# A change to a kernel

A Trainium2 kernel in raw Bass. Each change is traced through the code before it is run; then its result is given, and at the end why.

## The inputs

From the reference program:

~~~python
kernel_name = 'mk_flamingo_gated_d4_seqx_r4_f0add8'
~~~

The reference program's inputs, by name, type and shape:

~~~text
x: float32 [8, 256, 256]
ctx_768: float32 [8, 77, 192]
mask_BxS_bf1: bool [8, 256]
mask_BxS2_bf1: bool [8, 77]
g_xattn: float32 [4]
g_ffn: float32 [4]
L0_xattn_Wq: float32 [256, 128]
L0_xattn_Wk: float32 [192, 128]
L0_xattn_Wv: float32 [192, 256]
L0_xattn_W_film_in: float32 [256, 512]
L0_xattn_b_film_in: float32 [512]
L0_xattn_W_film_out: float32 [256, 512]
L0_xattn_b_film_out: float32 [512]
L0_xattn_g_norm_in: float32 [256]
L0_xattn_b_norm_in: float32 [256]
L0_xattn_g_norm_out: float32 [256]
L0_xattn_b_norm_out: float32 [256]
L0_xattn_g_ffn: float32 [256]
L0_xattn_b_ffn: float32 [256]
L0_xattn_W1: float32 [256, 1024]
L0_xattn_b1: float32 [1024]
L0_xattn_W2: float32 [1024, 256]
L0_xattn_b2: float32 [256]
L0_xattn_log_dt: float32 [256]
L0_xattn_A_re: float32 [256, 64]
L0_xattn_A_im: float32 [256, 64]
L0_xattn_C_re: float32 [256, 64]
L0_xattn_C_im: float32 [256, 64]
L0_xattn_D_skip: float32 [256]
L0_xattn_mod_gate: float32 []
L0_ffn_w_router: float32 [256, 8]
L0_ffn_w1: float32 [8, 256, 1024]
L0_ffn_b1: float32 [8, 1024]
L0_ffn_w2: float32 [8, 1024, 256]
L0_ffn_b2: float32 [8, 256]
L1_xattn_w_q: float32 [256, 1024]
L1_xattn_w_k: float32 [192, 1024]
L1_xattn_w_v: float32 [192, 1024]
L1_xattn_w_out: float32 [1024, 256]
L1_xattn_b_out: float32 [256]
L1_ffn_W1: float32 [8, 256, 1024]
L1_ffn_b1: float32 [8, 1024]
L1_ffn_W2: float32 [8, 1024, 256]
L1_ffn_b2: float32 [8, 256]
L1_ffn_Wr: float32 [256, 8]
L1_ffn_br: float32 [8]
L2_xattn_Wq: float32 [256, 1024]
L2_xattn_Wk: float32 [192, 1024]
L2_xattn_Wv: float32 [192, 1024]
L2_xattn_Wout: float32 [1024, 256]
L2_xattn_bout: float32 [256]
L2_ffn_router_w: float32 [8, 256]
L2_ffn_gate_w: float32 [8, 704, 256]
L2_ffn_up_w: float32 [8, 704, 256]
L2_ffn_down_w: float32 [8, 256, 704]
L3_xattn_Wq: float32 [256, 512]
L3_xattn_Wk: float32 [192, 512]
L3_xattn_Wv: float32 [192, 512]
L3_xattn_Wo: float32 [512, 256]
L3_xattn_bo: float32 [256]
L3_ffn_Wg: float32 [16, 256]
L3_ffn_We_gate: float32 [16, 128, 256]
L3_ffn_We_up: float32 [16, 128, 256]
L3_ffn_We_down: float32 [16, 256, 128]
L3_ffn_Ws_gate: float32 [512, 256]
L3_ffn_Ws_up: float32 [512, 256]
L3_ffn_Ws_down: float32 [256, 512]
L3_ffn_Wsg: float32 [1, 256]
~~~

## The kernel

This version passes the check below. Parts that the changes do not touch are left out, as marked.

~~~python
import math
from contextlib import ExitStack
import concourse.bass as bass
from concourse import mybir
F32 = mybir.dt.float32
F16 = mybir.dt.float16
U32 = mybir.dt.uint32
U8 = mybir.dt.uint8
ALU = mybir.AluOpType
ACT = mybir.ActivationFunctionType
X = mybir.AxisListType.X
P = 128
B, S, D = 8, 256, 256
NT = B * S // P
KD = D // P
G, DV = 77, 192
KC, CP = 2, DV // 2
GA = B * G
EPS = 1e-5
WSCALE = 64.0
INV = 1.0 / WSCALE
# ... lines 22 to 28 left out
CAPACITY = int(1.5 * B * S * 2 / 8)
# ... lines 30 to 41 left out
NRC = 48 + 34
J_X0, J_F0, J_X1, J_X2, J_X3, J_SH, J_E3 = 0, 1, 2, 4, 6, 7, 8
def build(nc, a, out):
    ctx = ExitStack()
    with ctx:
        def sb(name, shape, dt=F32):
            return ctx.enter_context(nc.sbuf_tensor(name, shape, dt))
        def sem(name):
            return ctx.enter_context(nc.semaphore(name))
        x = sb("x_resid", [P, NT, D])
# ... lines 52 to 58 stand in the diff
        wsp = sb("w_split", [P, 2, 2, SLOT], F16)
# ... lines 60 to 66 stand in the diff
        cst = sb("consts", [P, NCST])
# ... lines 68 to 74 stand in the diff
        rstd = sb("rstd", [P, NT])
        sm = sb("small", [P, 8, NT])
        xn = sb("xn", [P, 4, D])
        mk8 = sb("ctx_mask_u8", [P, GA], U8)
        tm8 = sb("text_mask_u8", [P, NT], U8)
        dsk = sb("skip", [P, D // 8])
        tmk = sb("text_mask", [P, NT])
        eps_t = sb("eps", [P, 1])
        spare = sb("credit_dummy", [1, 64])
        fits = sb("fits", [1, 4], U32)
        arena = sb("arena", [P, ARENA])
        ps = ctx.enter_context(nc.psum_tensor("ps", [P, 8, 512], F32))
        kdram = nc.dram_tensor("s4_kernel", [D, KROW, 2], F16, kind="Internal").ap()
        xnd = nc.dram_tensor("normed_rows", [B * S, D], F32, kind="Internal").ap()
        xacc = nc.dram_tensor("residual_rows", [B * S + TROWS, D], F32, kind="Internal").ap()
        wd = [nc.dram_tensor(f"split_experts_{l}", [8, P, (N1[l] + N2[l]) // 2], F32, kind="Internal").ap() for l in range(3)]
        class Area:
            def __init__(self, at=0):
                self.at = at
            def f32(self, *dims):
# ... lines 95 to 97 left out
                assert self.at <= ARENA, self.at
                return shaped(v, dims)
            def f16(self, *dims):
                n = math.prod(dims)
                v = arena[:, self.at:self.at + n // 2].bitcast(F16)
                self.at += n // 2
                assert self.at <= ARENA, self.at
# ... lines 105 to 111 left out
        s_const = sem("const_loaded")
# ... lines 113 to 127 left out
        def credit(name, n):
            s = sem(name)
            credits.append((s, n))
            return s
# ... lines 132 to 134 left out
        def barrier(eng, me, stage):
            eng.drain().then_inc(s_end[me], 1)
            for s in s_end:
                eng.wait_ge(s, stage + 1)
        def slot16(job):
            return wsp[:, job % 2]
        def mm3(out_ap, lhs, rhs, start, stop):
            pe.matmul(out_ap, lhs(0), rhs(0), start=start, stop=False)
            pe.matmul(out_ap, lhs(0), rhs(1), start=False, stop=False)
            return pe.matmul(out_ap, lhs(1), rhs(0), start=False, stop=stop)
# ... lines 145 to 153 left out
        class Norm:
# ... lines 155 to 157 left out
            xn, full, hi = sem("norm_tile_ready"), sem("norm_tile_transposed"), sem("norm_hi_ready")
# ... lines 159 to 184 left out
            def act_stats(self):
                act.wait_ge(self.var, self.rs + 1)
                act.activation(sm[:, 3], sm[:, 2], ACT.Sqrt, bias=eps_t[:, 0:1]).then_inc(self.std, 1)
# ... lines 188 to 190 left out
            def dve_low(self, i):
                for k in range(4):
                    t = 4 * i + k
                    dve.wait_ge(self.hi, self.rt + t + 1)
                    dve.tensor_tensor(xT[:, 1, :, bass.ds(t * P, P)], ps[:, k, 0:D].rearrange("p (c n) -> p c n", c=KD),
                                      xT[:, 0, :, bass.ds(t * P, P)], ALU.subtract).then_inc(self.free, 1)
# ... lines 197 to 236 left out
            def act_tiles(self):
                with act.Fori(0, NT // 4) as i:
                    for k in range(4):
# ... lines 240 to 242 left out
                        act.activation(xT[:, 0, :, bass.ds(t * P, P)], ps[:, k, 0:D].rearrange("p (c n) -> p c n", c=KD),
                                       ACT.Copy).then_inc(self.hi, 1)
# ... lines 245 to 262 left out
        class Route:
# ... lines 264 to 304 left out
            def tiles(self):
# ... lines 306 to 354 left out
                for c in range(4):
                    n = slice(8 * c, 8 * c + 8)
                    hi, lo = (v[:, 4 * c:4 * c + 4, :].rearrange("p t k -> p (t k)").unsqueeze(2)
# ... lines 358 to 424 left out
            def act_part(self):
                ne = 16 if self.layer == 3 else 8
                act.wait_ge(self.arg, self.layer + 1)
                act.activation(self.e[:, :, 0:self.E], self.e[:, :, 0:self.E], ACT.Exp).then_inc(self.ex, 1)
                if self.layer < 3:
                    for t in range(NT):
                        if t % 4 == 0:
                            act.wait_ge(self.s_oh, 4 * self.layer + t // 4 + 1)
                        m = act.activation(self.oh_tok[:, 2 * t:2 * t + 2, :], self.oh_hi[:, 2 * t:2 * t + 2, :], ACT.Copy,
                                           scale=tok1[:, t:t + 1])
                        if t % 4 == 3:
                            m.then_inc(self.s_tk, 1)
            def dve_part(self):
# ... lines 438 to 475 left out
                dve.wait_ge(self.ex, layer + 1)
# ... lines 477 to 511 left out
        class Ffn:
            def __init__(self, name, job, pairs, cols, act_fn, up, down, gated, bias1, b2_row,
                         weight, dst, each=False, area=0, single=False, experts=None, before=None):
# ... lines 515 to 538 left out
            def bank(self, j):
                return 2 * (j % 2) if self.gated else j % 4
# ... lines 541 to 570 left out
            def pe_part(self):
                ex = self.experts
                def begin(i0, off):
                    if ex:
                        pe.wait_ge(ex.s_w1[off], 8 * i0 + 16 + 16 * ex.loads[off])
                        pe.wait_ge(ex.s_w2[off], 8 * i0 + 16 + 16 * ex.loads[off])
                    else:
                        pe.wait_ge(s_w, self.job + i0 + off + 1)
                def up(off, h, g, k, j):
                    return ex.wu(off, h, g, k, j) if ex else self.up(wsp[:, (self.job + off) % 2, h], g, k, j)
                def down(off, h, m, j):
                    return ex.wd(off, h, m, j) if ex else self.down(wsp[0:m, (self.job + off) % 2, h], j)
                def unit_up(i0, off, c, j):
                    n = self.unit(i0, off, c, j)
                    m = self.cols[j]
                    bk = self.bank(j)
                    pe.wait_ge(self.s_h, n + 1)
                    for g in range(2 if self.gated else 1):
                        for k in range(KD):
                            last = mm3(ps[0:m, bk + g, :],
                                       lambda h: up(off, h, g, k, j),
                                       lambda h: xT[:, h, k, bass.ds(c * TOK, TOK)], k == 0, k == KD - 1)
                    last.then_inc(self.s_up, 1)
                def unit_down(i0, off, c, j):
                    n = self.unit(i0, off, c, j)
                    step = (i0 + off) * NCH + c
# ... lines 597 to 602 left out
                        pe.wait_ge(self.s_yfree, (n - self.units if self.each else step) + 1)
                    for q in range(Q):
                        if self.each:
                            o = ps[:, 4 + 2 * (j % 2) + q // 2, (q % 2) * D:(q % 2 + 1) * D]
# ... lines 607 to 613 stand in the diff
                                   first and self.b2_row is None, final)
                    last.then_inc(self.s_hfree, 1)
                def end(i0, off):
                    if ex:
                        pe.drain().then_inc(ex.s_act, ex.NH)
                        pe.drain().then_inc(ex.s_hfree, ex.NH)
                    else:
                        pe.drain().then_inc(s_wfree, 1)
                self.schedule(pe.Fori, unit_up, unit_down, begin, end)
                if ex:
# ... lines 624 to 626 left out
            def act_part(self):
                def unit_up(i0, off, c, j):
                    n = self.unit(i0, off, c, j)
                    m, r, bk = self.cols[j], j % self.R, self.bank(j)
# ... lines 631 to 633 left out
                    if self.bias1 is not None:
                        kw["bias"] = self.experts.bias1(off, j) if self.experts else b1c[:, self.bias1 + j:self.bias1 + j + 1]
                    to = self.hf[0:m, r, :] if self.gated else ps[0:m, bk, :]
                    act.activation(to, ps[0:m, bk, :], self.fn, scale=INV, **kw)\
# ... lines 638 to 640 left out
                    act.activation(self.hh[0:m, r, 0, :], ps[0:m, bk + 1 if self.gated else bk, :], ACT.Copy)\
                        .then_inc(self.s_hhi, 1)
                self.schedule(act.Fori, unit_up, nothing, nothing, nothing)
# ... lines 644 to 671 left out
        class Sorted:
# ... lines 673 to 731 left out
            def bias2(self, k):
                return self.w[0:33, k, self.n1 + 4096:self.n1 + 4352]
# ... lines 734 to 741 left out
            def walk(self, fori, eng):
                NH = self.NH
                def body(i, k, last):
# ... lines 745 to 762 left out
            def added(self, eng):
                for c in range(2):
                    eng.wait_ge(self.s_st[c], 32 * (self.loads[c] + (NTILE + 1 - c) // 2))
            def sp_part(self, sp, hook):
                sp.wait_ge(s_end[2], self.norm.stage)
                sp.dma_start(xacc[0:B * S].rearrange("(t p) d -> p t d", p=P), x[:]).then_inc(s_xac, 16)
                if self.layer == 0:
                    sp.dma_start(xacc[B * S:B * S + TROWS].rearrange("(t p) d -> p t d", p=P), x[:, 0:2, :]).then_inc(s_xac, 16)
# ... lines 771 to 832 left out
        class SortedACT:
            def __init__(self, F):
                self.F, self.slot_weights = F, nothing
            def turn(self, i, k):
                F = self.F
                act.wait_ge(F.s_tf, F.tile(i, k) + 1)
                act.activation(F.xe[:, k, 0, :], ps[:, 6 + k, :], ACT.Copy).then_inc(F.s_th, 1)
            def up(self, i, k, j):
# ... lines 841 to 843 left out
                if F.gated:
                    act.activation(F.hf[0:m, r, :], F.up_out(k, j, 0), F.fn, scale=INV).then_inc(F.s_act, 1)
# ... lines 846 to 850 left out
                act.activation(F.hh[0:m, r, 0, :], F.up_out(k, j, 1 if F.gated else 0), ACT.Copy).then_inc(F.s_hhi, 1)
            def down(self, i, k, j):
                pass
        class SortedDVE:
            def __init__(self, F):
                self.F, self.slot_weights = F, F.route.dve_slot_weights
            def turn(self, i, k):
                F = self.F
                dve.wait_ge(F.s_th, F.tile(i, k) + 1)
                dve.tensor_tensor(F.xe[:, k, 1, :], ps[:, 6 + k, :], F.xe[:, k, 0, :], ALU.subtract).then_inc(F.s_tl, 1)
            def up(self, i, k, j):
# ... lines 862 to 868 left out
                dve.tensor_tensor(F.hh[0:m, r, 1, :], hf, F.hh[0:m, r, 0, :], ALU.subtract).then_inc(F.s_h, 1)
# ... lines 870 to 923 left out
        def fits_of(eng, layer):
            return eng.value_load(fits[0:1, layer:layer + 1], min_val=0, max_val=1)
        class Attn:
            def __init__(self, name, jobq, jobk, inner, dh, layer, merged, before=None):
                self.name, self.jobq, self.jobk = name, jobq, jobk
                self.inner, self.dh, self.layer, self.merged = inner, dh, layer, merged
                self.NC = inner // P
                self.hpc = P // dh
                self.H = inner // dh
                self.scale = dh ** -0.5
                ar = Area()
                self.q = ar.f16(2, self.NC, S)
                self.o = ar.f16(2, self.NC, S)
                if merged:
                    self.k = ar.f16(2, self.NC, GA)
                    self.v = ar.f16(2, 5, inner)
                    self.pr = ar.f32(2, 2, GA)
                    self.G = self.H
                    self.kc = [P] * 4 + [GA - 4 * P]
                    self.NB = 5
                else:
                    self.k = ar.f16(2, self.NC, 2 * G)
                    self.v = ar.f16(2, inner)
                    self.pr = ar.f32(2, 2, 4, G)
                    self.G = self.NC // 2
                    self.NB = 4
                self.hl = ar.f16(2, 2, 2, self.NB * P)
                self.pT = ar.f16(2, 2, self.NB, S)
                self.mx = ar.f32(2, 2, 4)
                self.sm = ar.f32(2, 2, 4)
# ... lines 954 to 960 stand in the diff
                self.s_ex = credit(n + "_exp_done", 2) if merged else sem(n + "_exp_done")
                self.s_p = sem(n + "_norm_ready")
                self.s_hi = sem(n + "_probs_hi")
                self.s_lo = sem(n + "_probs_lo")
                self.s_tr = before.s_tr if before else [sem(f"probs_transposed{k}") for k in range(2)]
                self.tr0 = before.tr0 + 16 * B * before.G if before else 0
                self.s_z = None if merged else sem(n + "_zero_ready")
                self.s_half = sem(n + "_half_done") if merged else None
                self.plan()
            def events(self, T):
                G_, last = self.G, B * self.G
                b, g = divmod(T, G_)
                ev = []
                if 0 <= T - 1 < last:
                    ev.append(("norm",) + divmod(T - 1, G_))
                if T < last:
                    ev.append(("scores", b, g))
                if 0 <= T - 1 < last:
                    ev.append(("low",) + divmod(T - 1, G_))
                if T >= G_ + 3 and T % G_ == 3 % G_:
                    ob = (T - 3) // G_ - 1
                    ev += [("out", ob, 0), ("out", ob, 1)]
                if 0 <= T - 3 < last:
                    pb, pg = divmod(T - 3, G_)
                    ev.append(("pvhalf" if self.merged and pg % 2 == 0 else "pv", pb, pg))
                    if not self.merged and pg % 2 == 1 and pb + 1 < B:
                        ev.append(("v", pb + 1, pg // 2))
                if T < last and b + 1 < B and not self.merged:
                    ev.append(("q", b + 1, g))
                    if g % 2 == 1:
                        ev.append(("k", b + 1, g // 2))
                if T < last and self.merged and g % 2 == 0:
                    if g > 0 and b + 1 < B:
                        ev.append(("q", b + 1, g // 2 - 1))
# ... lines 995 to 1000 stand in the diff
                    self.first = [("kv", 0, e) for e in range(2 * self.NC + 10)]
                else:
                    self.first = [("k", 0, e) for e in range(self.NC // 4)] + \
# ... lines 1004 to 1048 stand in the diff
            def wo(self, h, c):
                at = KD * self.inner + c * D
                return wsp[:, self.jobq % 2, h, at:at + D]
            def koff(self):
                return 2048 if self.jobk == self.jobq else 0
            def wk(self, h, k, c):
                at = self.koff() + k * self.inner + c * P
                return wsp[0:CP, self.jobk % 2, h, at:at + P]
            def wv(self, h, k, c0, n):
                at = self.koff() + KC * self.inner + k * self.inner + c0
                return wsp[0:CP, self.jobk % 2, h, at:at + n]
            def kv_entries(self, i):
                r = []
                if self.merged:
                    for c in range(self.NC):
                        for half in range(2):
                            n0 = half * (GA // 2)
                            def fill(bk, c=c, n0=n0):
                                for k in range(KC):
                                    m = mm3(ps[:, bk, 0:GA // 2], lambda h: self.wk(h, k, c),
                                            lambda h: ctxs[:, h, k, n0:n0 + GA // 2], k == 0, k == KC - 1)
                                return m
                            r.append((fill, [(lambda bk: ps[:, bk, 0:GA // 2],
                                              lambda h, c=c, n0=n0: self.k[:, h, c, n0:n0 + GA // 2], 0.5 * INV)]))
                    for kc, rows in enumerate(self.kc):
                        for half in range(2):
                            def fill(bk, kc=kc, rows=rows, half=half):
                                for k in range(KC):
                                    m = mm3(ps[0:rows, bk, :], lambda h: ctxs[:, h, k, kc * P:kc * P + rows],
                                            lambda h: self.wv(h, k, half * 512, 512), k == 0, k == KC - 1)
# ... lines 1079 to 1096 left out
                for half in range(self.inner // 512):
                    def fill(bk, half=half):
                        for k in range(KC):
                            m = mm3(ps[0:G, bk, :], lambda h: ctxs[:, h, k, bass.ds(i * G, G)],
                                    lambda h: self.wv(h, k, half * 512, 512), k == 0, k == KC - 1)
                        return m
                    r.append((fill, [(lambda bk: ps[0:G, bk, :],
                                      lambda h, half=half: self.v[0:G, h, half * 512:(half + 1) * 512], INV)]))
                return r
            def q_entries(self, i):
                r = []
                for c0 in range(0, self.NC, 2):
                    def fill(bk, c0=c0):
                        for c in range(2):
                            for k in range(KD):
                                m = mm3(ps[:, bk, c * S:(c + 1) * S], lambda h: self.wq(h, k, c0 + c),
                                        lambda h: xT[:, h, k, bass.ds(i * S, S)], k == 0, k == KD - 1)
                        return m
                    r.append((fill, [(lambda bk: ps[:, bk, :],
                                      lambda h, c0=c0: self.q[:, h, c0:c0 + 2, :].rearrange("p c n -> p (c n)"),
                                      -3.0 * self.scale * INV if self.merged else INV)]))
                return r
        class AttnPE:
            def __init__(self, A):
                self.A = A
            def event(self, k, b, g, i):
                A = self.A
# ... lines 1124 to 1135 stand in the diff
                    pe.wait_ge(A.s_tr[g % 2], A.tr0 + 32 * A.half(U, i))
# ... lines 1137 to 1153 stand in the diff
                    pe.wait_ge(A.s_ex if A.merged else A.s_ar, 2 * T + t + 1)
                    if A.merged:
                        for half in range(2):
                            n0 = half * (GA // 2)
                            m = mm3(ps[:, 2 * t + half, 0:GA // 2],
                                    lambda h: A.q[:, h, g, t * P:(t + 1) * P],
                                    lambda h: A.k[:, h, g, n0:n0 + GA // 2], True, True)
                    else:
                        for c in range(2):
                            m = mm3(ps[:, 2 * (g % 2) + t, c * 2 * G:(c + 1) * 2 * G],
# ... lines 1164 to 1166 left out
            def pv(self, g, bk, k):
                A = self.A
                if A.merged:
                    at = 0 if k == "pvhalf" else S
                    for kc in range(5):
                        rows = A.kc[kc]
                        m = mm3(ps[:, bk, at:at + S], lambda h: A.v[0:rows, h, kc, g * P:(g + 1) * P],
                                lambda h: A.pT[0:rows, g % 2, h, kc, :], kc == 0, kc == 4)
                else:
                    for c in range(2):
                        for b in range(2):
                            hd = 2 * c + b
                            col = (4 * g + hd) * A.dh
                            m = mm3(ps[b * 64:(b + 1) * 64, bk, c * S:(c + 1) * S],
                                    lambda h: A.v[0:G, h, col:col + A.dh],
                                    lambda h: A.pT[0:G, g % 2, h, hd, :], True, True)
                m.then_inc(A.s_pf if k == "pv" else A.s_half, 1)
        class AttnACT:
            def __init__(self, A):
                self.A = A
            def event(self, k, b, g, i):
                A = self.A
                T, U, r = b * A.G + g + i * A.G, b * A.G + g, g % 2
                if k in ("kv", "k", "v", "q", "pv"):
# ... lines 1191 to 1197 stand in the diff
                        act.wait_ge(A.s_ar, 2 * T + t + 1 + A.car)
                        if A.merged:
                            act.activation(A.pr[:, r, t, :].rearrange("p (a n) -> p a n", a=2),
                                           ps[:, 2 * t:2 * t + 2, 0:GA // 2], ACT.Exp,
                                           scale=-1.0, bias=A.mx[:, r, t, 0:1],
                                           accum_out=A.sm[:, r, t, 0:1])
                            act.drain().then_inc(A.s_ex, 1)
                        else:
                            v = A.pr[:, r, t, :, :]
                            act.activation(v, v, ACT.Exp, scale=A.scale).then_inc(A.s_ex, 1)
                elif k == "norm":
# ... lines 1209 to 1220 stand in the diff
            def event(self, k, b, g, i):
                A = self.A
                T, r = b * A.G + g + i * A.G, g % 2
                if k in ("kv", "k", "v", "q", "pv"):
# ... lines 1225 to 1251 stand in the diff
                    dve.wait_ge(A.s_sf, 2 * T + t + 1)
                    if A.merged:
                        src = ps[:, 2 * t:2 * t + 2, 0:GA // 2]
                        dve.tensor_reduce(A.mx[:, r, t, 0:1], src, mybir.AxisListType.XY, ALU.min).then_inc(A.s_ar, 1)
                    else:
# ... lines 1257 to 1259 left out
                        dve.tensor_tensor(A.pr[:, r, t, :, :], src,
                                          A.mx[:, r, t, :].unsqueeze(2).to_broadcast([P, 4, G]), ALU.subtract)\
                            .then_inc(A.s_ar, 1)
            def norm(self, T, r):
                A = self.A
                dve.wait_ge(A.s_ex, 2 * T + 2 + A.cex)
                if A.merged:
                    dve.reciprocal(A.sm[:, r, :, 1:2], A.sm[:, r, :, 0:1]).then_inc(A.s_p, 1)
                else:
                    dve.tensor_reduce(A.sm[:, r, :, :], A.pr[:, r, :, :, :], X, ALU.add)
                    dve.drain()
                    dve.reciprocal(A.sm[:, r, :, :], A.sm[:, r, :, :])
                    dve.drain()
                    dve.tensor_tensor(A.pr[:, r].rearrange("p t h k -> p (t h) k"), A.pr[:, r].rearrange("p t h k -> p (t h) k"),
                                      A.sm[:, r].rearrange("p t h -> p (t h)").unsqueeze(2).to_broadcast([P, 8, G]),
                                      ALU.mult).then_inc(A.s_p, 1)
        class AttnSP:
            def __init__(self, A, sp):
                self.A, self.sp = A, sp
            def run(self, between):
                A, sp = self.A, self.sp
                for T in range(B * A.G):
                    r = T % 2
                    if T >= 2:
# ... lines 1284 to 1286 left out
                        else:
                            sp.wait_ge(A.s_pf, A.use["pv", b, g] + 1)
                    for t in range(2):
                        sp.wait_ge(A.s_lo, 2 * T + t + 1)
                        sp.dma_start_transpose(A.pT[:, r, :, :, t * P:(t + 1) * P].rearrange("p h c n -> p (h c) n"),
                                               A.hl[:, r, t].rearrange("p h n -> p (h n)")).then_inc(A.s_tr[r], 16)
                    between(T)
        def odrain(A):
            def f(g):
                c0 = g - 1 if A.merged else 2 * g
# ... lines 1297 to 1299 left out
        def attn_stage(A, stage):
            A.odrain = odrain(A)
            def pe_part():
                for j in sorted({A.jobq, A.jobk}):
                    pe.wait_ge(s_w, j + 1)
                if not A.merged:
                    pe.wait_ge(A.s_z, 1)
                A.walk(pe.Fori, AttnPE(A))
                pe.drain().then_inc(s_wfree, len({A.jobq, A.jobk}))
                barrier(pe, 0, stage)
            def act_part():
                if not A.merged:
                    act.wait_ge(A.s_z, 1)
                A.walk(act.Fori, AttnACT(A))
                barrier(act, 1, stage)
            def dve_part():
                if not A.merged:
                    dve.memset(A.k[:, :, :, :].rearrange("p h c n -> p (h c n)"), 0.0)
                    dve.memset(A.hl[:].rearrange("p r t h (c n) -> p (r t h c) n", n=P)[:, :, G:P], 0.0)
# ... lines 1319 to 1332 stand in the diff
            prog["act"].append(act_part)
            prog["dve"].append(dve_part)
        def small(n):
            return xT[:].rearrange("p a b c -> p (a b c)")[:, 2 * D * n:2 * D * (n + 1)].bitcast(F32)
        ARE, AIM, CRE, CIM, LDT = (small(n) for n in range(5))
        DT, IMC, T1, T2, T3, DCR, DCI, RE, T4, T5, T6 = (small(n) for n in range(5, 16))
        class KGen:
            def __init__(self):
# ... lines 1341 to 1347 left out
                self.kp = shaped(self.w.rearrange("p a b -> p (a b)")[:, 0:512].bitcast(F16), (32, 16, 2))
                self.zero = self.w.rearrange("p a b -> p (a b)")[:, 1024:1280].bitcast(F16)
# ... lines 1350 to 1357 left out
            def act_part(self):
                n = [0]
                def step(dst, src, fn, **kw):
# ... lines 1361 to 1364 left out
                act.wait_ge(s_const, N_CONST)
# ... lines 1366 to 1376 left out
            def dve_part(self):
# ... lines 1378 to 1384 left out
                def ask(count=1):
                    dve.drain().then_inc(self.s_d, count)
# ... lines 1387 to 1392 left out
                dve.wait_ge(s_const, N_CONST)
# ... lines 1394 to 1503 left out
        class Attn0:
            def __init__(self):
# ... lines 1506 to 1523 left out
                self.s_hi = sem("a0_hi_done")
                self.s_lo = sem("a0_dve_done")
# ... lines 1526 to 1544 left out
            def pe_batch(self, i, film):
# ... lines 1546 to 1557 left out
                pe.wait_ge(self.s_lo, 4 * i + 1)
# ... lines 1559 to 1565 left out
                pe.wait_ge(self.s_lo, 4 * i + 2)
# ... lines 1567 to 1569 left out
                pe.wait_ge(self.s_lo, 4 * i + 3)
# ... lines 1571 to 1574 left out
            def pe_film(self, i, t):
                pe.wait_ge(self.s_lo, 4 * i + 4)
# ... lines 1577 to 1591 left out
            def act_batch(self, i, film):
# ... lines 1593 to 1596 left out
                act.activation(self.q[:, 0, :], ps[:, 2, 0:S], ACT.Copy, scale=INV).then_inc(self.s_hi, 1)
# ... lines 1598 to 1602 left out
                act.activation(self.w[:], self.w[:], ACT.Exp, scale=DH0 ** -0.5).then_inc(self.s_ex, 1)
                act.wait_ge(self.s_f, 4 * i + 3)
                act.activation(self.amT[0:G, 0, :], ps[0:G, 5, 0:S], ACT.Copy).then_inc(self.s_hi, 1)
                act.wait_ge(self.s_f, 4 * i + 4)
                settled(act)
                act.activation(xT[:, 0, :, bass.ds(i * S, S)], shaped(ps[:, 6, :], (KD, S)), ACT.Copy)\
                    .then_inc(self.s_hi, 1)
# ... lines 1610 to 1614 left out
            def dve_part(self):
# ... lines 1616 to 1620 left out
                dve.wait_ge(s_rows, N_ROWS)
# ... lines 1622 to 1634 left out
            def dve_batch(self, i, film):
                dve.wait_ge(self.s_hi, 3 * i + 1)
# ... lines 1637 to 1639 left out
                dve.scalar_tensor_tensor(self.q[:, 1, :], ps[:, 2, 0:S], INV, self.q[:, 0, :], ALU.mult, ALU.subtract)\
                    .then_inc(self.s_lo, 1)
# ... lines 1642 to 1677 left out
                dve.drain().then_inc(self.s_lo, 1)
                dve.wait_ge(self.s_hi, 3 * i + 2)
                dve.tensor_tensor(self.amT[0:G, 1, :], ps[0:G, 5, 0:S], self.amT[0:G, 0, :], ALU.subtract)\
                    .then_inc(self.s_lo, 1)
                dve.wait_ge(self.s_hi, 3 * i + 3)
                dve.tensor_tensor(xT[:, 1, :, bass.ds(i * S, S)], shaped(ps[:, 6, :], (KD, S)),
                                  xT[:, 0, :, bass.ds(i * S, S)], ALU.subtract).then_inc(self.s_lo, 1)
# ... lines 1685 to 1705 left out
        class Conv:
# ... lines 1707 to 1722 left out
            def pe_part(self):
# ... lines 1724 to 1739 left out
                with pe.Fori(0, NT // 2) as i:
                    for par in range(2):
                        t = 2 * i + par
                        pe.wait_ge(self.s_ffree, t + 1)
                        for k in range(KD):
                            m = mm3(ps[:, 4 + par, :], lambda h: xT[:, h, k, bass.ds(t * P, P)],
# ... lines 1746 to 1748 left out
            def dve_part(self):
                with dve.Fori(0, D // TG // TR) as i:
# ... lines 1751 to 1757 left out
                with dve.Fori(0, NT // 2) as i:
                    for par in range(2):
                        t = 2 * i + par
                        dve.wait_ge(self.s_ff, t + 1)
                        dve.scalar_tensor_tensor(f, ps[:, 4 + par, :], sm[:, 4, 1:2], row(R_FO, 2 * D), ALU.mult, ALU.add)\
                            .then_inc(self.s_ffree, 1)
                        dve.drain()
                        dve.tensor_tensor(y[:, t, :], y[:, t, :], f[:, 0:D], ALU.mult)
                        dve.drain()
                        dve.tensor_tensor(y[:, t, :], y[:, t, :], f[:, D:2 * D], ALU.add)
                        dve.drain()
# ... lines 1769 to 1775 stand in the diff
            prog["dve"].append(lambda: barrier(dve, 2, n))
            prog["act"].append(lambda: barrier(act, 1, n))
            prog["pe"].append(lambda: barrier(pe, 0, n))
            stage[0] += 1
# ... lines 1780 to 1793 left out
        def load_rows():
            act.dma_start(rows[:], a["rows"].partition_broadcast(P)).then_inc(s_rows, 16)
# ... lines 1796 to 1969 left out
        def pool_piece(pool):
            def split(n):
# ... lines 1972 to 1982 left out
                to = stg[:, p.staged % 2] if p.dram is not None else wsp[0:p.rows, p.job % 2]
# ... lines 1984 to 1995 left out
                for c0, c1 in blocks:
                    pool.tensor_tensor(to[:, 1, at + c0:at + c1], raw[0:height, n % 2, c0:c1],
                                       to[:, 0, at + c0:at + c1], ALU.subtract)
                pool.drain().then_inc(s_pc, 1)
                if p.last:
# ... lines 2001 to 2009 stand in the diff
        def _(sp):
            sp.dma_start(cst[:], a["cst"]).then_inc(s_const, 16)
            sp.dma_start(xT[:].rearrange("p a b c -> p (a b c)")[:, 0:8 * D].bitcast(F32), a["s4"]).then_inc(s_const, 16)
            sp.dma_start(LDT, a["ldt"].partition_broadcast(P)).then_inc(s_const, 16)
            sp.dma_start(sc[:], a["sc"].partition_broadcast(P)).then_inc(s_const, 16)
            sp.dma_start(mk8[:], a["cmask"].partition_broadcast(P)).then_inc(s_const, 16)
            sp.dma_start(tm8[:], a["tmask"]).then_inc(s_const, 16)
# ... lines 2017 to 2027 stand in the diff
                for l in range(2):
                    b1v = b1c[:, 8 + 64 * l:72 + 64 * l].rearrange("p (e n) -> p e n", e=8)
                    sp.dma_start(wd[l][:, :, 2048:2056].rearrange("e p n -> p e n"), b1v).then_inc(s_wdb, 16)
                    for r0, p0, n in ((0, 0, 33), (33, 1, 31), (64, 1, 31), (95, 1, 31), (126, 1, 2)):
                        sp.dma_start(wd[l][:, r0:r0 + n, (N1[l] + 4096) // 2:(N1[l] + 4352) // 2].rearrange("e p n -> p e n"),
                                     b2s[p0:p0 + n, 1 + 8 * l:9 + 8 * l, :].bitcast(F32)).then_inc(s_wdb, 16)
            load, store = sp_piece(sp)
            for step_ in STREAM:
                if isinstance(step_, Sorted):
                    step_.sp_part(sp, lambda t: t in HOOKS[step_] and load(HOOKS[step_][t]))
                elif isinstance(step_, Attn):
# ... lines 2039 to 2048 left out
                    assert len(beside) <= step_.G * B // 2 or step_ is a3
# ... lines 2050 to 2061 left out
        def _(pool):
            start_carrier(pool)
            pool.memset(dsk[:], 0.0).then_inc(s_zero, 1)
            for col, (s, n) in enumerate(credits):
                pool.memset(spare[:, col:col + 1], 0.0).then_inc(s, n)
            pool.memset(ones[:], 1.0)
            pool.memset(eps_t[:], EPS)
            pool.memset(b2s.rearrange("p a b -> p (a b)"), 0.0)
# ... lines 2070 to 2076 stand in the diff
                i.then_inc(s_pst, 1)
                pool.wait_ge(s_pst, n_step[0])
            ch = [ctxs[:, h].rearrange("p k n -> p (k n)") for h in range(2)]
            step(pool.tensor_copy(ch[0], ctxr))
            pool.tensor_tensor(ch[1], ctxr, ch[0], ALU.subtract)
            step(pool.tensor_scalar(rwr, rwr, WSCALE, 1.0, ALU.mult, ALU.mult))
            step(pool.tensor_copy(rws[:, 0], rwr))
            pool.tensor_tensor(rws[:, 1], rwr, rws[:, 0], ALU.subtract)
            b2f = b2s.rearrange("p a b -> p (a b)")
            for r in (0, 32):
# ... lines 2087 to 2093 stand in the diff
                if isinstance(step_, Attn):
                    for n in BESIDE[step_]:
                        split(n)
                elif isinstance(step_, Sorted):
                    SortedPool(step_, pool).run(lambda t: t - 3 in HOOKS[step_] and split(HOOKS[step_][t - 3]))
# ... lines 2099 to 2178 left out
~~~

## The check

Each version is built for the chip and then run in the instruction-level simulator with its race detector on. The run must end, and the outputs must be finite and agree with the reference within bounds. A version can fail by a data race, a semaphore race, a deadlock, NaN or inf, wrong values, a read of memory that it has not written, or a refusal by the build. The simulator fills memory that was never written with NaN and refuses most reads of bytes that still belong to an earlier tile.

## Change 1, to the kernel above

~~~diff
--- before.py
+++ after.py
@@ -52,7 +52,7 @@
         xT = sb("xT", [P, 2, KD, B * S], F16)
         raw = sb("w_raw", [P, 2, PIECE])
         stg = sb("w_staged", [P, 2, 2, PIECE], F16)
-        b2s = stg[0:33].rearrange("p a h n -> p (a h n)")[:, 0:17 * D].rearrange("p (e n) -> p e n", e=17)
+        b2s = stg[0:33].rearrange("p a h n -> p (a h n)")[:, 0:20 * D].rearrange("p (e n) -> p e n", e=20)
         iota16 = sb("iota16", [P, P], F16)
         less = sb("less", [P, 8, 8])
         tok1 = sb("token_numbers", [P, NT])
@@ -60,7 +60,7 @@
         ctxs = sb("ctx_split", [CP, 2, KC, GA], F16)
         rws = sb("router_split", [P, 2, NRC], F16)
         b1c = sb("b1_cols", [P, 136])
-        b2m = sb("b2_mlp", [33, D], F16)
+        b2m = sb("b2_mlp_out", [33, 4, D], F16)
         ones = sb("ones16", [P, P], F16)
         tri = sb("tri16", [P, P], F16)
         rev = sb("rev16", [P, P], F16)
@@ -68,7 +68,6 @@
         ident, iota = cst[:, 0:P], cst[:, C_IOTA:C_IOTA + 16]
         sc = sb("scalars", [P, 17])
         tg = sb("tanh_gates", [P, 8])
-        brow = sb("bout_rows", [P, 3, D])
         wgt = sb("expert_weights", [P, NT, 17])
         st6 = sb("bn_stats", [P, NT, 6])
         mean = sb("mean", [P, NT])
@@ -607,7 +606,7 @@
                         else:
                             o = ps[:, 4 + q, 0:D]
                         if first and self.b2_row is not None:
-                            b2 = ex.bias2(off) if ex else b2m[:]
+                            b2 = ex.bias2(off) if ex else b2m[:, 0, :]
                             pe.matmul(o, ones[0:33, :], b2, start=True, stop=False)
                         last = mm3(o, lambda h: self.hh[0:m, r, h, q * P:(q + 1) * P],
                                    lambda h: down(off, h, m, j),
@@ -954,7 +953,7 @@
                 n = name
                 self.s_pf = sem(n + "_proj_full")
                 self.s_ph = sem(n + "_proj_hi")
-                self.s_pfree = credit(n + "_proj_free", 2)
+                self.s_pfree = credit(n + "_proj_free", 4)
                 self.s_sf = sem(n + "_scores_full")
                 self.car, self.cex = (0, 2) if merged else (4, 0)
                 self.s_ar = sem(n + "_exp_arg") if merged else credit(n + "_exp_arg", 4)
@@ -995,6 +994,11 @@
                     elif g == 0 and b > 0:
                         ev.append(("q", b, G_ // 2 - 1))
                 return ev
+            def uses_first(self, T):
+                ev = self.events(T)
+                if self.merged or any(e[0] == "out" for e in ev):
+                    return ev
+                return [e for e in ev if e[0] in ("pv", "v", "q", "k")] + [e for e in ev if e[0] not in ("pv", "v", "q", "k")]
             def plan(self):
                 G_ = self.G
                 if self.merged:
@@ -1004,45 +1008,55 @@
                                  [("v", 0, e) for e in range(self.inner // 512)]
                 self.first += [("q", 0, e) for e in range(self.NC // 2)]
                 self.tail = [e for T in range(B * G_, B * G_ + 4) for e in self.events(T)]
+                self.tail_act = [e for T in range(B * G_, B * G_ + 4) for e in self.uses_first(T)]
                 bodies = [[e for T in range(b * G_, (b + 1) * G_) for e in self.events(T)] for b in range(B)]
+                self.bodies_act = [[e for T in range(b * G_, (b + 1) * G_) for e in self.uses_first(T)] for b in range(B)]
                 rel = [[(k, b - n, g) for k, b, g in body] for n, body in enumerate(bodies)]
                 self.bodies = bodies
                 self.h = next(h for h in range(B) if rel[h] == rel[B - 2])
                 assert all(r == rel[self.h] for r in rel[self.h:B - 1])
                 self.use, self.high = {}, {}
+                n_use = 0
+                self.pad = -sum(k in ("k", "v", "q", "out") or (k == "pv" and not self.merged) or k == "pvhalf"
+                                for k, b, g in bodies[self.h]) % 4
                 for k, b, g in self.first + [e for x_ in bodies for e in x_] + self.tail:
                     if k in ("kv", "k", "v", "q", "out") or k == "pvhalf" or (k == "pv" and not self.merged):
                         key = (k, b, g) if k != "pvhalf" else ("pv", b, g + 1)
-                        self.use[key] = len(self.use)
+                        self.use[key] = n_use
+                        n_use += self.count(key)
                         if k != "out":
                             self.high[key] = len(self.high)
                 self.su = self.use["pv", 3, 1] - self.use["pv", 2, 1]
                 self.sh = self.high["pv", 3, 1] - self.high["pv", 2, 1]
-                assert self.su % 2 == 0
+                assert self.su % 4 == 0
             def walk(self, fori, eng):
+                on_act = isinstance(eng, AttnACT)
+                bodies, tail = (self.bodies_act, self.tail_act) if on_act else (self.bodies, self.tail)
                 for e in self.first:
                     eng.event(*e, 0)
-                for body in self.bodies[:self.h]:
+                for body in bodies[:self.h]:
                     for e in body:
                         eng.event(*e, 0)
                 with fori(0, B - 1 - self.h) as i:
-                    for e in self.bodies[self.h]:
+                    for e in bodies[self.h]:
                         eng.event(*e, i)
-                for e in self.bodies[B - 1] + self.tail:
+                for e in bodies[B - 1] + tail:
                     eng.event(*e, 0)
             def half(self, T, i):
                 return T // 2 + 1 + i * (self.G // 2)
+            def count(self, key):
+                return 1 + self.pad if key[0] == "out" and key[2] == 1 else 1
             def u(self, key, i):
                 return self.use[key] + self.su * i
-            def bank67(self, key):
-                return 6 + self.use[key] % 2
+            def bank(self, key):
+                return 4 + self.use[key] % 4
             def entry(self, k, b, e, i):
                 if k == "q":
                     return self.q_entries(b + i)[e]
                 kv = self.kv_entries(b + i)
                 return kv[e] if k in ("kv", "k") else kv[self.NC // 4 + e]
-            def heads(self, v):
-                return v.rearrange("p (h k) -> p h k", h=4)[:, :, 0:G]
+            def heads(self, r, half):
+                return self.hl[:, r, :, half, :].rearrange("p t (h k) -> p t h k", h=4)[:, :, :, 0:G]
             def wq(self, h, k, c):
                 w = wsp[:, self.jobq % 2, h]
                 return w[:, k * self.inner + c * P:k * self.inner + (c + 1) * P]
@@ -1124,12 +1138,12 @@
                 T, U = b * A.G + g + i * A.G, b * A.G + g
                 if k in ("kv", "k", "v", "q"):
                     pe.wait_ge(A.s_pfree, A.u((k, b, g), i) + 1)
-                    A.entry(k, b, g, i)[0](A.bank67((k, b, g))).then_inc(A.s_pf, 1)
+                    A.entry(k, b, g, i)[0](A.bank((k, b, g))).then_inc(A.s_pf, 1)
                 elif k == "scores":
                     need = A.use["q", b, g // 2 if A.merged else g]
                     if not A.merged:
                         need = max(need, A.use["k", b, g // 2])
-                    pe.wait_ge(A.s_pfree, need + A.su * i + 3)
+                    pe.wait_ge(A.s_pfree, need + A.su * i + 5)
                     self.scores(T, g)
                 elif k in ("pvhalf", "pv"):
                     key = ("pv", b, g + (k == "pvhalf"))
@@ -1137,17 +1151,18 @@
                     if k == "pvhalf" or not A.merged:
                         pe.wait_ge(A.s_pfree, A.u(key, i) + 1)
                     if not A.merged and g % 2 == 0:
-                        pe.wait_ge(A.s_pfree, A.u(("v", b, g // 2), i) + 3)
-                    self.pv(g, A.bank67(key), k)
+                        pe.wait_ge(A.s_pfree, A.u(("v", b, g // 2), i) + 5)
+                    self.pv(g, A.bank(key), k)
                 elif k == "out":
                     key = ("out", b, g)
                     pe.wait_ge(A.s_pfree, A.u(key, i) + 1)
                     if g == 0:
-                        pe.wait_ge(A.s_pfree, A.u(("pv", b, A.G - 1), i) + 3)
+                        pe.wait_ge(A.s_pfree, A.u(("pv", b, A.G - 1), i) + 5)
+                    pe.matmul(ps[:, A.bank(key), 0:D], ones[0:33, :], b2m[:, A.layer, :], start=True, stop=False)
                     for c in range(A.NC):
-                        m = mm3(ps[:, A.bank67(key), 0:D], lambda h: A.o[:, h, c, g * P:(g + 1) * P],
-                                lambda h: A.wo(h, c), c == 0, c == A.NC - 1)
-                    m.then_inc(A.s_pf, 1)
+                        m = mm3(ps[:, A.bank(key), 0:D], lambda h: A.o[:, h, c, g * P:(g + 1) * P],
+                                lambda h: A.wo(h, c), False, c == A.NC - 1)
+                    m.then_inc(A.s_pf, A.count(key))
             def scores(self, T, g):
                 A = self.A
                 for t in range(2):
@@ -1191,7 +1206,7 @@
                     key = (k, b, g)
                     act.wait_ge(A.s_pf, A.u(key, i) + 1)
                     for view, dst, scale in A.entry(k, b, g, i)[1] if k != "pv" else [A.odrain(g)]:
-                        m = act.activation(dst(0), view(A.bank67(key)), ACT.Copy, scale=scale)
+                        m = act.activation(dst(0), view(A.bank(key)), ACT.Copy, scale=scale)
                     m.then_inc(A.s_ph, 1)
                 elif k == "scores":
                     for t in range(2):
@@ -1209,12 +1224,12 @@
                     if U >= 2:
                         act.wait_ge(A.s_tr[r], A.tr0 + 32 * (A.half(U, i) - 1))
                     act.wait_ge(A.s_p, T + 1)
-                    for t in range(2):
-                        if A.merged:
-                            m = act.activation(A.hl[:, r, t, 0, 0:GA], A.pr[:, r, t, :], ACT.Copy, scale=A.sm[:, r, t, 1:2])
-                        else:
-                            m = act.activation(A.heads(A.hl[:, r, t, 0, :]), A.pr[:, r, t, :, :], ACT.Copy)
-                        m.then_inc(A.s_hi, 1)
+                    if A.merged:
+                        for t in range(2):
+                            act.activation(A.hl[:, r, t, 0, 0:GA], A.pr[:, r, t, :], ACT.Copy, scale=A.sm[:, r, t, 1:2])\
+                                .then_inc(A.s_hi, 1)
+                    else:
+                        act.activation(A.heads(r, 0), A.pr[:, r, :, :, :], ACT.Copy).then_inc(A.s_hi, 2)
         class AttnDVE:
             def __init__(self, A):
                 self.A = A
@@ -1225,27 +1240,26 @@
                     key = (k, b, g)
                     dve.wait_ge(A.s_ph, A.high[key] + A.sh * i + 1)
                     for view, dst, scale in A.entry(k, b, g, i)[1] if k != "pv" else [A.odrain(g)]:
-                        m = dve.scalar_tensor_tensor(dst(1), view(A.bank67(key)), scale, dst(0), ALU.mult, ALU.subtract)
+                        m = dve.scalar_tensor_tensor(dst(1), view(A.bank(key)), scale, dst(0), ALU.mult, ALU.subtract)
                     m.then_inc(A.s_pfree, 1)
                 elif k == "norm":
                     self.norm(T, r)
                 elif k == "scores":
                     self.maxima(T, g, r)
                 elif k == "low":
-                    for t in range(2):
-                        dve.wait_ge(A.s_hi, 2 * T + t + 1)
-                        hi, lo = A.hl[:, r, t, 0, :], A.hl[:, r, t, 1, :]
-                        if A.merged:
-                            m = dve.scalar_tensor_tensor(lo[:, 0:GA], A.pr[:, r, t, :], A.sm[:, r, t, 1:2], hi[:, 0:GA],
-                                                         ALU.mult, ALU.subtract)
-                        else:
-                            m = dve.tensor_tensor(A.heads(lo), A.pr[:, r, t, :, :], A.heads(hi), ALU.subtract)
-                        m.then_inc(A.s_lo, 1)
+                    if A.merged:
+                        for t in range(2):
+                            dve.wait_ge(A.s_hi, 2 * T + t + 1)
+                            dve.scalar_tensor_tensor(A.hl[:, r, t, 1, 0:GA], A.pr[:, r, t, :], A.sm[:, r, t, 1:2],
+                                                     A.hl[:, r, t, 0, 0:GA], ALU.mult, ALU.subtract).then_inc(A.s_lo, 1)
+                    else:
+                        dve.wait_ge(A.s_hi, 2 * T + 2)
+                        dve.tensor_tensor(A.heads(r, 1), A.pr[:, r, :, :, :], A.heads(r, 0), ALU.subtract).then_inc(A.s_lo, 2)
                 elif k == "out":
                     dve.wait_ge(A.s_pf, A.u((k, b, g), i) + 1)
                     xo = x[:, 2 * (b + i) + g, :]
-                    dve.scalar_tensor_tensor(xo, ps[:, A.bank67((k, b, g)), 0:D], sm[:, 4, 0:1], xo, ALU.mult, ALU.add)\
-                        .then_inc(A.s_pfree, 1)
+                    dve.scalar_tensor_tensor(xo, ps[:, A.bank((k, b, g)), 0:D], sm[:, 4, 0:1], xo, ALU.mult, ALU.add)\
+                        .then_inc(A.s_pfree, A.count((k, b, g)))
             def maxima(self, T, g, r):
                 A = self.A
                 for t in range(2):
@@ -1319,14 +1333,10 @@
                 else:
                     dve.memset(A.hl[:].rearrange("p r t h n -> p (r t h) n")[:, :, GA:5 * P], 0.0)
                 dve.tensor_scalar(sm[:, 4, 0:1], tg[:, A.layer:A.layer + 1], INV, None, ALU.mult)
-                dve.tensor_scalar(brow[:, A.layer - 1, :], brow[:, A.layer - 1, :], tg[:, A.layer:A.layer + 1], None, ALU.mult)
                 if A.merged:
                     dve.drain()
                 else:
                     dve.drain().then_inc(A.s_z, 1)
-                with dve.Fori(0, NT) as t:
-                    dve.tensor_tensor(x[:, t, :], x[:, t, :], brow[:, A.layer - 1, :], ALU.add)
-                dve.drain()
                 A.walk(dve.Fori, AttnDVE(A))
                 barrier(dve, 2, stage)
             prog["pe"].append(pe_part)
@@ -1769,7 +1779,7 @@
                         dve.tensor_tensor(y[:, t, :], y[:, t, :], xtext[:, t, :], ALU.add)
                         dve.drain()
         s_rows = sem("rows_loaded")
-        N_CONST, N_ROWS = 16 * 9, 16
+        N_CONST, N_ROWS = 16 * 8, 16
         stage = [0]
         def finish_stage():
             n = stage[0]
@@ -2001,9 +2011,9 @@
                     pool.drain().then_inc(s_w, 1)
             return split
         tmpw = wsp[:].rearrange("p a h n -> p (a h n)").bitcast(F32)
-        b2r = tmpw[0:33, 0:17 * D]
-        ctxr = tmpw[0:CP, 17 * D:17 * D + KC * GA]
-        rwr = tmpw[:, 17 * D + KC * GA:17 * D + KC * GA + NRC]
+        b2r = tmpw[0:33, 0:20 * D]
+        ctxr = tmpw[0:CP, 20 * D:20 * D + KC * GA]
+        rwr = tmpw[:, 20 * D + KC * GA:20 * D + KC * GA + NRC]
         s_tmp = sem("temporaries_loaded")
         s_zero = sem("skip_cleared")
         @block.sync
@@ -2017,11 +2027,11 @@
             sp.wait_ge(s_zero, 1)
             sp.dma_start(dsk[0:P:16, :], a["dskip"]).then_inc(s_const, 16)
             sp.dma_start(b1c[:], a["b1"]).then_inc(s_const, 16)
-            sp.dma_start(brow[:].rearrange("p a b -> p (a b)"), a["brow"].partition_broadcast(P)).then_inc(s_const, 16)
             sp.dma_start(ctxr, a["ctx"]).then_inc(s_tmp, 16)
             sp.dma_start(rwr, a["wr"]).then_inc(s_tmp, 16)
             for r in (0, 32):
-                sp.dma_start(b2r[r:r + 1], a["b2"]).then_inc(s_tmp, 16)
+                sp.dma_start(b2r[r:r + 1, 0:17 * D], a["b2"]).then_inc(s_tmp, 16)
+                sp.dma_start(b2r[r:r + 1, 17 * D:20 * D], a["brow"].rearrange("(a n) -> a n", a=1)).then_inc(s_tmp, 16)
             sp.dma_start(x[:], a["x"]).then_inc(s_x, 16)
             def biases():
                 sp.wait_ge(s_cdone, 1)
@@ -2070,7 +2080,7 @@
             pool.wait_ge(s_const, N_CONST)
             pool.tensor_copy(tri[:], cst[:, C_TRI:C_TRI + P])
             pool.tensor_copy(rev[:], cst[:, C_REV:C_REV + P])
-            pool.wait_ge(s_tmp, 64)
+            pool.wait_ge(s_tmp, 96)
             n_step = [0]
             def step(i):
                 n_step[0] += 1
@@ -2087,7 +2097,8 @@
                 step(pool.tensor_scalar(b2r[r:r + 1], b2r[r:r + 1], WSCALE, 1.0, ALU.mult, ALU.mult))
                 step(pool.tensor_copy(b2f[r:r + 1], b2r[r:r + 1]))
             step(pool.tensor_tensor(b2f[32:33], b2r[32:33], b2f[32:33], ALU.subtract))
-            pool.tensor_copy(b2m[:], b2s[:, 0, :])
+            pool.tensor_copy(b2m[:, 0, :], b2s[:, 0, :])
+            pool.tensor_copy(b2m[:, 1:4, :], b2s[:, 17:20, :])
             pool.drain().then_inc(s_cdone, 1)
             split = pool_piece(pool)
             for step_ in STREAM:
~~~

### Trace

1. The hunks in order:
 - `b2s` goes from 17 to 20 rows of D inside `stg`.
 - `b2m` becomes [33,4,D] F16, and `brow` is removed.
 - `Ffn` reads `b2m[:, 0, :]`.
 - The `s_pfree` credit goes from 2 to 4.
 - `uses_first` is added and reorders the ACT queue.
 - `plan`, `walk`, `count` and `bank` are new or changed: banks 4..7, with `pad` in the use numbers.
 - `heads` gets a t dimension.
 - PE waits move from +3 to +5, and `out` gains a bias matmul.
 - ACT norm and DVE low merge both t halves in the non-merged case.
 - The brow scaling and the x addition loop are removed.
 - `N_CONST` is 16*8; `b2r`, `ctxr` and `rwr` shift; two brow DMAs join `s_tmp`, now 96; one more copy goes into `b2m`.

2. Does the staging fit? `b2s` needs 20*256 = 5120 F16 elements of the 4*PIECE in `stg`, so PIECE >= 1280. The PIECE line is left out, and the old width only shows PIECE >= 1088. In `tmpw`, the end is 5120 + 2*616 + 82 = 6434 F32, against 2*SLOT. An inner=1024 attention slot uses `KD * inner + NC*D` = 4096 elements, so SLOT >= 4096 gives at least 8192. That view fits. The net SBUF change is +1536 - 3072 bytes per partition, a decrease.

3. Who writes `b2m[:, 1:4, :]`? SP loads brow into `b2r[r, 17*D:20*D]` for r = 0 and 32. The `s_tmp` DMAs are ctx, wr and 2*(b2, brow) = 6, which is 96 and equals the wait. Pool scales by 64, copies to `b2f` rows 0 and 32, and subtracts on row 32, each through `step`, which waits on `s_pst`. The other rows are zero from the memset. The whole path stays within the same partitions, so no Q7 core reads another's output. PE reads after `s_w`, which pool increments from a drain later in its program than the copy. Every byte is written and ordered before use.

4. The printed `s_const` DMAs are cst, s4, ldt, sc, mk8, tm8, dskip and b1 = 8, so 128 is exact. The brow source was formerly given to `partition_broadcast(P)` against a flattened 768-wide destination, which fits a one-dimensional array; the new `"(a n) -> a n"` with a=1 then gives [1,768]. Its declaration is left out.

5. Is the bias value right? Before, x gained brow*tg. Now PSUM holds 64*bias (hi row 0 plus lo row 32, through `ones`) plus 64*o·wo, and DVE multiplies by `sm[:, 4, 0:1]` = tg/64. The results match. The index `layer - 1` into brow becomes `layer` in `b2m`, whose entry 0 is the mlp row, so this is consistent. The bias matmul has start=True and the later `mm3` calls pass start False. The PSUM page of the Trainium skill says the first matmul clears the bits and later ones add, so the group is sound. The removed loop's drain ordered only x; the drain after the `sm` write remains.

6. Do banks 4..7 meet other users? Scores use `2*(g%2)+t` or `2*t+half`, which is 0..3. Other stages are separated by `barrier`, in which PE, ACT and DVE each drain and wait for one another. Nothing else writes 4 or 5 during this stage.

7. Credits: use u waits for `s_pfree` >= u+1, and with 4 credits that means use u-4 is freed, the previous owner of bank u%4. Waiting for use `need` itself to be freed takes need+1+4 = need+5. The constants agree.

8. Padding, inner=1024 non-merged, G=4: one body has 4 q, 2 k, 2 v, 4 pv, 2 out = 14, so pad = 2 and su = 16. For G=2: 2+1+1+2+2 = 8, pad 0. Merged with G=8: 4 q + 4 pvhalf + 2 out = 10, pad 2, su 12. All are multiples of 4, so `bank` is constant over loop trips. With out 1 at u and pad 2, PE increments `s_pf` by 3 and DVE increments `s_pfree` by 3. The next use is u+3 and needs u-1 freed. Use u+4 has out 1's bank and needs u freed. The absolute `use` in the SP wait includes the pads as well.

9. Can the merged pv, numbered at pvhalf but signalled at pv, be overtaken? pvhalf falls at odd T and its pv at T+1. out falls at T%8==3 before that T's pvhalf, and q comes after pv at even T. No use lies between them.

10. Can the ACT reorder deadlock? At T, ACT now waits for pv, v, q, k before norm(T-1), while DVE's low(T-1) waits for norm and precedes DVE's frees for T. v comes at even T and k at odd T, so there are at most three uses u..u+2. The last needs u-2 freed, which belongs to an earlier T already finished on DVE. PE scores(T) needs only maxima(T-2). pv(T-3) needs transposes fed by low(T-3), issued by DVE at T-2. When out adds two uses, `uses_first` returns the original order, so DVE has passed low before the extra banks are needed. Example G=4, T=7: out u and u+1, pv u+4, q u+5, k u+6, the first two freed by DVE's out. No cycle forms. In the tail the counts are smaller.

11. Does the reorder open a data hazard? ACT's q(b+1,g) write waits for `s_pf` from a matmul issued after scores(b,g). The Trainium skill's TensorE page says matmuls complete in program order, so the reader has finished. k, v and o follow the same pattern. The relative order of uses is kept, so `high` and `s_ph` still match.

12. Merged t halves: one ACT instruction adds 2 to `s_hi`; DVE waits 2T+2 and adds 2 to `s_lo`; SP's waits 2T+1 and 2T+2 are both met by complete data. ACT first waits `s_tr[r]` for both transposes of T-2. The `heads(r, half)` shape is [P,2,4,77] with steps 1024, 128 and 1, equal in shape to `A.pr[:, r]`. It has three free dimensions, and the vector operand page of the Trainium skill names three 3-D patterns for that layout. `pr` is overwritten by maxima(T+2), after low(T) on DVE, and that low waited for ACT.

13. Forecast: the riskiest new access is the four-bank rotation with padded use numbers. It is closed by `assert self.su % 4 == 0` and the u+1 wait against four credits. The reordered ACT queue is closed by the three-use limit. What stays open is PIECE and the declared shape of brow, both on unprinted lines. No printed line shows a fault, so a pass is expected.

Verdict before the run: it passes the check (chance of passing: 86 in 100).

### Result

The version passed the check. It also gave the right result on a Trainium2 chip.

## Why change 1 passed

A near version deadlocked:

~~~text
DeadlockException: Deadlock detected!
simulate(): machine quiescent with 6 timeline(s) still parked — deadlock:
  Core 0: DVE waits for ACT, ACT waits for PE, PE waits for DVE.
  The program has branches, so an instruction said to be still to come may never run.
  Core 0: DVE is stuck at I-18958 (EventSemaphore, just before kernel.py:1257): a1_probs_hi (Sem199) is 12 and must be >= 14. ACT I-14603 (Activation, kernel.py:1232) adds 2 on each pass of its loop, and ACT is stuck in that loop at I-14676; 8 more instructions would add to it.
[cut]
~~~

From that version to this one:

~~~diff
--- before.py
+++ after.py
@@ -997,5 +997,5 @@
             def uses_first(self, T):
                 ev = self.events(T)
-                if self.merged:
+                if self.merged or any(e[0] == "out" for e in ev):
                     return ev
                 return [e for e in ev if e[0] in ("pv", "v", "q", "k")] + [e for e in ev if e[0] not in ("pv", "v", "q", "k")]
~~~

The riskiest edit is ACT's new order. `uses_first` moves "pv", "v", "q" and "k" ahead of "norm", while DVE still runs "low" of T-1 before its frees for T. The code's rule is that use u waits for `s_pfree` >= u+1, and the credit is 4.

An out slot such as T=7 with G=4 has out at u and u+1, pv at u+4, q at u+5 and k at u+6 (pad 2). Before DVE's "out", `s_pfree` is only u+4, but pv needs u+5. The near version's ACT therefore waits for pv before norm(6), PE's pv waits for DVE's frees, and DVE waits in low(6) for that norm.

The message fits. `a1_probs_hi` is 12, the two increments each of T=0..5, and must reach 14 = 2*6+2. T=7 is the first slot with "out" when G=4. The cycle is DVE on ACT, ACT on PE, PE on DVE; that PE stands at pv is likely, since its wait is not printed.

`if self.merged or any(e[0] == "out" for e in ev):` `return ev` keeps norm first in those slots. Elsewhere a slot has at most three uses, and the last needs only u-2 freed, which belongs to an earlier slot.

The trace in hindsight. The forecast was right. Step 10 decided it, with the out-slot case worked at T=7.

Step 3 is false in "no Q7 core reads another's output". The subtract on `b2f[32:33]` starts at partition 32, so core 0 writes that row; the copy from `b2s[:, 17:20, :]` starts at 0, so core 2 reads it. The `step` wait on `s_pst` orders them.

Step 10 is false in "PE scores(T) needs only maxima(T-2)". It also waits for `s_pfree` >= need + su*i + 5, met by q and k frees of an earlier body, or of `self.first` when b is 0.

Steps 2 and 4 left PIECE and the shape of `brow` open, on unprinted lines. The build and run settle that both fit.

To carry over. When one engine's queue is reordered under a rotating bank credit, count each slot's uses against the credit, and check the slots with extra uses separately: a moved wait must not need a free that another engine issues only after the work now placed behind that wait.
